# A change to a kernel

A Trainium2 kernel in raw Bass. Each change is traced through the code before it is run; then its result is given, and at the end why.

## The inputs

From the reference program:

~~~python
kernel_name = 'mk_adaln_d1_jaxref_r4_1d2b17'
_drawn_inputs = setup_inputs
def setup_inputs(seed: int=0):
    np.random.seed(seed)
    _w = jnp.asarray
    def _L0_attn_setup():
        import jax, jax.numpy as jnp
        import numpy as np
        HIDDEN = 1024
        HEAD_DIM = 128
        N_Q_HEADS = 32
        N_KV_HEADS = 8
        SLIDING_WINDOW = 256
        ROPE_THETA = 10000.0
        BATCH, SEQ = (1, 512)
        def _rope(t, pos):
            d = t.shape[-1]
            half = d // 2
            inv_freq = ROPE_THETA ** (-jnp.arange(half, dtype=jnp.float32) / half)
            ang = pos[:, None].astype(jnp.float32) * inv_freq[None, :]
            cos = jnp.cos(ang)[None, :, None, :]
            sin = jnp.sin(ang)[None, :, None, :]
            t1, t2 = (t[..., :half], t[..., half:])
            return jnp.concatenate([t1 * cos - t2 * sin, t1 * sin + t2 * cos], axis=-1)
        key = jax.random.key(seed)
        ks = jax.random.split(key, 5)
        w_scale = HIDDEN ** (-0.5)
        return {'x': jax.random.normal(ks[0], (BATCH, SEQ, HIDDEN), jnp.float32), 'wq': jax.random.normal(ks[1], (HIDDEN, N_Q_HEADS * HEAD_DIM), jnp.float32) * w_scale, 'wk': jax.random.normal(ks[2], (HIDDEN, N_KV_HEADS * HEAD_DIM), jnp.float32) * w_scale, 'wv': jax.random.normal(ks[3], (HIDDEN, N_KV_HEADS * HEAD_DIM), jnp.float32) * w_scale, 'wo': jax.random.normal(ks[4], (N_Q_HEADS * HEAD_DIM, HIDDEN), jnp.float32) * w_scale}
    _L0_attn_in = _L0_attn_setup()
    def _L0_ffn_setup():
        import jax, jax.numpy as jnp
        import numpy as np
        N_EXPERTS = 8
        TOP_K = 2
        D_MODEL = 1024
        RANK = 64
        key = jax.random.key(seed)
        k0, k1, k2, k3 = jax.random.split(key, 4)
        inputs = jax.random.normal(k0, (4, 512, D_MODEL), dtype=jnp.float32)
        gate_w = jax.random.normal(k1, (N_EXPERTS, D_MODEL), dtype=jnp.float32) * 0.02
        lora_A = jax.random.normal(k2, (N_EXPERTS, RANK, D_MODEL), dtype=jnp.float32) * 0.02
        lora_B = jax.random.normal(k3, (N_EXPERTS, D_MODEL, RANK), dtype=jnp.float32) * 0.02
        return {'inputs': inputs, 'gate_w': gate_w, 'lora_A': lora_A, 'lora_B': lora_B}
    _L0_ffn_in = _L0_ffn_setup()
    _L0_c = _w((lambda *s: np.random.randn(*s).astype(np.float32) * 0.05)(4, 1024))
    _L0_wmod = _w((lambda *s: np.random.randn(*s).astype(np.float32) * 0.05)(1024, 6 * 1024) * 1024 ** (-0.5))
    _d = {'L0_attn_x': _L0_attn_in['x'], 'L0_attn_wq': _L0_attn_in['wq'], 'L0_attn_wk': _L0_attn_in['wk'], 'L0_attn_wv': _L0_attn_in['wv'], 'L0_attn_wo': _L0_attn_in['wo'], 'L0_ffn_gate_w': _L0_ffn_in['gate_w'], 'L0_ffn_lora_A': _L0_ffn_in['lora_A'], 'L0_ffn_lora_B': _L0_ffn_in['lora_B'], 'L0_c': _L0_c, 'L0_wmod': _L0_wmod}
    _x0 = _d['L0_attn_x']
    _d['L0_attn_x'] = jax.random.normal(jax.random.fold_in(jax.random.key(seed), 1), (4, 512, 1024), dtype=_x0.dtype)
    del _x0
    return _d
def setup_inputs(seed=0):
    import zlib
    import numpy as np
    out = dict(_drawn_inputs(seed))
    spreads = {}
    factors = {'L0_ffn_gate_w': 3.524, 'L0_ffn_lora_A': 3.049, 'L0_ffn_lora_B': 3.055}
    for name, (base, spread) in spreads.items():
        noise = np.random.default_rng([zlib.crc32(name.encode()), seed]).standard_normal(out[name].shape)
        drawn = base * np.exp(spread * noise) if base else spread * noise
        out[name] = jnp.asarray(drawn.astype(out[name].dtype))
    for name, factor in factors.items():
        out[name] = (out[name] * factor).astype(out[name].dtype)
    return out
~~~

## The kernel

This version passes the check below. Parts that the changes do not touch are left out, as marked.

~~~python
from contextlib import ExitStack
import numpy as np
import concourse.bass as bass
from concourse import mybir
F32 = mybir.dt.float32
F32R = mybir.dt.float32r
U32 = mybir.dt.uint32
ALU = mybir.AluOpType
ACT = mybir.ActivationFunctionType
P = 128
BATCH, SEQ, D = 4, 512, 1024
HEADS, KV = 32, 8
GQ = HEADS // KV
HD = 128
WINDOW = 256
KT = D // P
QT = SEQ // P
UNITS = QT * GQ
SCALE = HD ** -0.5
EPS = 1e-5
E, R = 8, 64
ET = E * R // P
TILES = BATCH * QT
FAR = 3.0e38
NEG = -3.0e38
GROUPS = BATCH * KV
NC = 10
FAST_N = 256
LA = 3
LAG = 3
V_TURN = LA + 2
def key_tiles(i):
    return list(range(max(0, i - WINDOW // P), i + 1))
def constants():
    half = HD // 2
    inv = (np.float32(10000.0) ** (-np.arange(half, dtype=np.float32) / np.float32(half))).astype(np.float32)
    ang = inv[:, None] * np.arange(SEQ, dtype=np.float32)[None, :]
    cos, sin = np.cos(ang).astype(np.float32), np.sin(ang).astype(np.float32)
    p, j = np.arange(P)[:, None], np.arange(P)[None, :]
    mask = np.zeros((P, 3 * P), np.float32)
    mask[:, :P][~(j > p)] = NEG
    mask[:, 2 * P:][~(j <= p)] = NEG
    return {
        "cos": np.concatenate([cos, cos]),
        "sin": np.concatenate([-sin, sin]),
        "mask": mask,
        "ident": np.eye(P, dtype=np.float32),
        "iota": np.tile(np.arange(E, dtype=np.float32), (P, 1)),
    }
def adaln_block(nc, x, wq, wk, wv, wo, gate_wT, lora_aT, lora_bT, c, wmod, cos, sin, mask, ident, iota, out):
    x_rows = x.rearrange("b s d -> (b s) d")
    out_rows = out.rearrange("b s d -> (b s) d")
    mod_d = nc.dram_tensor("mod_scratch", (6 * BATCH, D), F32, kind="Internal").ap()
    x1_d = nc.dram_tensor("x1_scratch", (BATCH * SEQ, D), F32, kind="Internal").ap()
    with ExitStack() as top:
        def sb(stack, name, shape, dt=F32):
            return stack.enter_context(nc.sbuf_tensor(name, shape, dt))
        def sem(name):
            return top.enter_context(nc.semaphore(name))
        bank = [top.enter_context(nc.psum_tensor(f"bank{i}", [P, 512], F32)) for i in range(8)]
        ident_t = sb(top, "ident_t", [P, P])
# ... lines 62 to 68 left out
        s_id = sem("s_id")
        def plain(ins):
            return ins.wait_op(s_id, 16, "sem-ge")
        s_wm = [sem(f"s_wm{i}") for i in range(4)]
# ... lines 73 to 77 left out
        LNB = [5, 6, 3, 4, 7]
        LATE = (2, 5, 3, 4)
        LATE_BANK = [7, 5, 7, 5]
        SLICES = len(LATE) * KT
        def late_slice(eng, i):
            part, k = LATE[i // KT], i % KT
            eng.dma_start(acc[:, i % 4, :], wmod[k * P:(k + 1) * P, part * D:(part + 1) * D]).then_inc(s_wp[i % 4], 16)
        def p0_sp(eng):
            eng.dma_start(c_in[:], c.rearrange("b (k p) -> (b k) p", p=P)).then_inc(s_c0, 16)
            eng.dma_start(ident_t[:], ident).then_inc(s_id, 16)
            load_chunk(eng, 0, 5, 0)
            for k in range(KT):
# ... lines 90 to 110 left out
        def p0_act(eng):
            eng.wait_ge(s_c0, 16)
            eng.activation(c_sig[:], c_in[:], ACT.Exp, scale=-1.0).then_inc(s_sig, 1)
            first_chunk(eng, False)
            act_ln_sqrt(eng, 0)
            for j in (0, 1, 2):
                act_chunk(eng, 0, j)
            eng.wait_ge(s_mm0, KT)
            eng.activation(swapped[0][:], bank[2][:], ACT.Copy).then_inc(s_mr0, 1)
            for k in range(KT):
                act_ln_chunk(eng, 0, k, LNB[k % 5])
                if k in (3, 5):
                    act_chunk(eng, 0, 3 if k == 3 else 4)
            act_rope(eng, 0, 0)
            act_chunk(eng, 0, 5)
            for r in range(1, 1 + GQ):
                act_rope(eng, 0, r)
                if r >= 3:
                    q = r - 3
                    eng.wait_ge(s_gs, q + 1)
                    for j in range(4):
                        eng.dma_start(mod_d[LATE[q] * BATCH:(LATE[q] + 1) * BATCH, j * 256:(j + 1) * 256],
                                      mrow[q][32 * j:32 * j + BATCH, :]).then_inc(s_md[q], 16)
            for q in (2, 3):
                eng.wait_ge(s_mm1, KT * (q + 1))
                eng.wait_ge(s_md[q - 2], 64)
                eng.activation(mrow[q % 2][:], bank[LATE_BANK[q]][:, 0:256], ACT.Copy).then_inc(s_mr1, 1)
        def dve_late_gate(eng, q):
            raw = bank[LATE_BANK[q]][:, 0:256]
            eng.wait_ge(s_mm1, KT * (q + 1))
            v = 5 * q
            eng.tensor_scalar(mabs[:], raw, -1.0, None, ALU.mult).then_inc(s_gt, 1)
            eng.tensor_scalar(msgn[:], raw, 0.0, 2.0, ALU.is_ge, ALU.mult).then_inc(s_gt, 1)
            eng.wait_ge(s_gt, v + 2)
            eng.tensor_tensor(mabs[:], mabs[:], raw, ALU.max).then_inc(s_gt, 1)
            eng.tensor_scalar(msgn[:], msgn[:], -1.0, None, ALU.add).then_inc(s_gt, 1)
            eng.wait_ge(s_gt, v + 4)
            eng.tensor_scalar(mabs[:], mabs[:], 0.25, None, ALU.max).then_inc(s_gt, 1)
            eng.wait_ge(s_gt, v + 5)
            eng.tensor_tensor(mrow[q][:], msgn[:], mabs[:], ALU.mult).then_inc(s_gs, 1)
        def dve_late_columns(eng, q):
            s = LATE[q] % 3
            eng.wait_ge(s_mt1, q - 1)
            src = bank[6][:, 0:256].rearrange("p (c j q) -> p j c q", c=2, j=4)
            for j in range(4):
                dst = modT[1][:, :, s, 2 * j:2 * j + 2].rearrange("p b c -> p c b")
                eng.tensor_scalar(dst, src[:, j, :, 0:BATCH], float(s), None, ALU.add).then_inc(s_mod1, 1)
        def p0_dve(eng):
            eng.memset(cT[:], 0.0).then_inc(s_sil, 1)
            eng.wait_ge(s_sig, 1)
            eng.tensor_scalar(c_sig[:], c_sig[:], 1.0, None, ALU.add).then_inc(s_sil, 1)
            eng.wait_ge(s_sil, 2)
            eng.reciprocal(c_sig[:], c_sig[:]).then_inc(s_sil, 1)
            eng.wait_ge(s_sil, 3)
            eng.tensor_tensor(c_in[:], c_in[:], c_sig[:], ALU.mult).then_inc(s_sil, 1)
            eng.wait_ge(s_ct, 1)
            eng.tensor_copy(cT[:, :, 0:BATCH], bank[1][:, 0:KT * BATCH].rearrange("p (b k) -> p k b", b=BATCH)).then_inc(s_ctc, 1)
# ... lines 168 to 171 left out
            for s in range(2):
                for j in range(2):
                    dst = modT[0][:, :, s, 4 * j:4 * j + 4].rearrange("p b c -> p c b")
                    eng.tensor_scalar(dst, src[:, 2 * s + j, :, 0:BATCH], float(s), None, ALU.add).then_inc(s_mod0, 1)
            eng.wait_ge(s_mod0, 4)
            dve_ln_mod(eng, 0)
            for k in range(KT):
                dve_ln_chunk(eng, 0, k)
            eng.wait_ge(s_cst, 48)
            for r in range(1 + GQ):
                dve_rope(eng, 0, r)
                if r in (2, 4):
                    dve_late_gate(eng, r // 2 - 1)
            for q in (2, 3):
                dve_late_columns(eng, q)
            eng.wait_ge(s_mod1, 8)
            eng.wait_ge(s_mm1, SLICES)
            eng.memset(acc[:], 0.0).then_inc(s_acc0, 1)
        def pe_late_slices(eng, first, last):
            for i in range(first, last):
                q, k = divmod(i, KT)
                if k == 0 and q == 0:
                    eng.wait_ge(s_h, KT)
                if k == 0 and q >= 2:
                    eng.wait_ge(s_gs, q - 1)
                eng.wait_ge(s_wp[i % 4], 16 * (i // 4 + 1))
                for j in range(4):
                    m = eng.matmul(bank[LATE_BANK[q]][32 * j:32 * j + 32, 0:256], cT[:, k, :], acc[:, i % 4, j * 256:(j + 1) * 256],
                                   start=k == 0, stop=k == KT - 1)
                m.then_inc(s_mm1, 1)
        def pe_late_turn(eng, q):
            eng.wait_ge(s_mr1, q - 1)
            if q == 3:
                eng.wait_ge(s_mod1, 4)
            for cc in range(2):
                m = eng.transpose(bank[6][:, cc * P:(cc + 1) * P], mrow[q % 2][:, cc * P:(cc + 1) * P], ident_t[:])
            m.then_inc(s_mt1, 1)
        def p0_pe(eng):
            eng.wait_ge(s_id, 16)
            eng.wait_ge(s_sil, 4)
            eng.transpose(bank[1][:, 0:KT * BATCH], c_in[:], ident_t[0:KT * BATCH, 0:KT * BATCH]).then_inc(s_ct, 1)
            eng.wait_ge(s_ctc, 1)
            for k in range(KT):
# ... lines 215 to 227 left out
            for k in range(KT):
# ... lines 229 to 234 left out
                if k == KT - 1:
                    mk.then_inc(s_proj, 1)
                mq = mm3(eng, bank[1][:], sl(w_q, lambda t: t[:, k, 0:HD]), sl(hT, lambda t: t[:, k, :]), k == 0, k == KT - 1)
            mq.then_inc(s_proj, 1)
            pe_late_slices(eng, 0, 4)
            for h in range(1, GQ):
# ... lines 241 to 249 left out
        p1 = ExitStack()
        def sl(pair, f):
            return tuple(f(t) for t in pair)
        def split_pair(stack, name, shape):
            return sb(stack, name + "_hi", shape, F32R), sb(stack, name + "_lo", shape, F32R)
# ... lines 255 to 262 left out
        w_v = split_pair(p1, "w_v", [P, KT, HD])
        hT = split_pair(p1, "hT", [P, KT, SEQ])
        acc = sb(p1, "acc", [P, QT, D])
        stage = [sb(p1, f"stage{i}", [P, 1024]) for i in range(2)]
        swapped = [sb(p1, f"swapped{i}", [P, SEQ]) for i in range(2)]
# ... lines 268 to 271 left out
            cT = sb(a, "cT", [P, KT, 32])
# ... lines 273 to 275 left out
        prob = sb(p1, "prob", [P, GQ, 3 * P])
        cos_t = sb(p1, "cos_t", [P, SEQ])
        sin_t = sb(p1, "sin_t", [P, SEQ])
        mask_t = sb(p1, "mask_t", [P, 3 * P])
        nbias = sb(p1, "nbias", [P, UNITS])
        rowsum = sb(p1, "rowsum", [P, UNITS])
        rrow = sb(p1, "rrow", [P, UNITS])
# ... lines 283 to 295 left out
        s_proj = sem("s_proj")
        s_wo = sem("s_wo")
        s_act = sem("s_act")
        s_dve = sem("s_dve")
        s_swp = sem("s_swp"); s_rs = sem("s_rs"); s_ra = sem("s_ra"); s_rh = sem("s_rh")
        s_qk = sem("s_qk")
        s_vt = sem("s_vt"); s_vh = sem("s_vh"); s_v = sem("s_v")
        s_S = sem("s_S"); s_msk = sem("s_msk"); s_exp = sem("s_exp"); s_rl = sem("s_rl"); s_nrm = [sem(f"s_nrm{h}") for h in range(GQ)]
        s_T = sem("s_T"); s_pth = sem("s_pth"); s_ptl = sem("s_ptl"); s_pv = sem("s_pv"); s_oh = sem("s_oh"); s_ol = sem("s_ol")
# ... lines 305 to 308 left out
        LN_STEPS = 3 * QT + 8
        s_wor = sem("s_wor"); s_st2 = sem("s_st2")
        def bank_free(eng, n, name):
            before = {"Q1": 1, "Q2": 2, "Q3": 3, "V": 4}
            if name in before:
                eng.wait_ge(s_rs, 5 * n + before[name])
        def chunk_source(j, g):
            if j == 0 or j == 5:
                w = wv if j == 0 else wk
                return w[:, bass.ds(g * HD, HD)].rearrange("(k p) n -> p k n", p=P), "p (k n) -> p k n", dict(n=HD)
            if j <= 4:
                k = 2 * (j - 1)
                return wq[k * P:(k + 2) * P, bass.ds(g * GQ * HD, GQ * HD)].rearrange("(k p) n -> p k n", p=P), "p (k n) -> p k n", dict(k=2)
            return wo[bass.ds(g * GQ * HD + (j - 6) * HD, HD), :], None, None
        def load_chunk(eng, slot, j, g):
            src, pat, kw = chunk_source(j, g)
            dst = stage[slot][:]
            if pat:
                dst = dst.rearrange(pat, **kw)
            eng.dma_start(dst, src).then_inc(s_stage[slot], 16)
        def p1_sp(eng):
            with eng.Fori(1, GROUPS) as n:
                for j in range(NC):
                    eng.wait_ge(s_split, 10 * n + j + 1)
                    load_chunk(eng, (1 + j) % 2, j, (n + 1) % KV if j == 5 else n % KV)
        s_hi = sem("s_hi")
        def chunk(j):
# ... lines 336 to 347 left out
            return slot, dst, src
        def act_chunk(eng, n, j):
            slot, dst, src = chunk(j)
            if j == 0:
                eng.wait_ge(s_proj, 6 * n + 1)
            elif j == 5:
                eng.wait_ge(s_proj, 6 * n + 2)
            elif j == 6:
                eng.wait_ge(s_wo, 8 * n + 1)
            eng.wait_ge(s_stage[slot], 16 * (5 * n + (1 + j) // 2 + 1))
            eng.activation(dst[0], src, ACT.Copy).then_inc(s_hi, 1)
        def pool_chunk(eng, n, j):
            slot, dst, src = chunk(j)
            eng.wait_ge(s_hi, 10 * n + j + 2)
            eng.tensor_tensor(dst[1], src, dst[0].bitcast(F32), ALU.subtract).then_inc(s_split, 1)
        def first_chunk(eng, pool):
            slot, dst, src = chunk(5)
            if pool:
                eng.wait_ge(s_hi, 1)
                eng.tensor_tensor(dst[1], src, dst[0].bitcast(F32), ALU.subtract).then_inc(s_split, 1)
            else:
                eng.wait_ge(s_stage[slot], 16)
                eng.activation(dst[0], src, ACT.Copy).then_inc(s_hi, 1)
        def p1_pool(eng):
            first_chunk(eng, True)
            with eng.Fori(0, GROUPS) as n:
                for j in range(NC):
                    pool_chunk(eng, n, j)
        def mm3(eng, o, st, mv_, start, stop):
            eng.matmul(o, st[0], mv_[0], start=start, stop=False)
            eng.matmul(o, st[0], mv_[1], start=False, stop=False)
            return eng.matmul(o, st[1], mv_[0], start=False, stop=stop)
        def pe_project(eng, n, name, w, cols, bk, waits, late=None):
            bank_free(eng, n, name)
            for k in range(KT):
                if k in waits:
                    eng.wait_ge(*waits[k])
                m = mm3(eng, bank[bk][:], sl(w, lambda t: t[:, k, cols]), sl(hT, lambda t: t[:, k, :]), k == 0, k == KT - 1)
                if k == KT - 1:
                    m.then_inc(s_proj, 1)
                if late is not None and k % 4 == 3:
                    pe_late_slices(eng, late + k // 2 - 1, late + k // 2 + 1)
        SBANK = [bank[2], bank[3], bank[4]]
        def pe_wo(eng, n, half):
            t, c = divmod(half, 2)
            if half == 0:
                eng.wait_ge(s_split, 10 * n + 12)
            if c == 0:
                eng.wait_ge(s_ol, QT * n + t + 1)
            if half >= 3:
                eng.wait_ge(s_wor, 8 * n + half - 1)
            for h in range(GQ):
                m = mm3(eng, SBANK[half % 3][:], sl(qo, lambda q: q[:, h, t * P:(t + 1) * P]),
                        sl(w_o, lambda w: w[:, h, c * 512:(c + 1) * 512]), h == 0, h == GQ - 1)
            m.then_inc(s_wo, 1)
        OBANK = [bank[7], bank[1]]
        def pe_scores(eng, n, u):
            i, h = divmod(u, GQ)
            kts = key_tiles(i)
            if i == 0:
                eng.wait_ge(s_qk, 5 * n + 2 + h)
            if u >= 3:
                eng.wait_ge(s_msk, UNITS * n + u - 2)
            cols = max(P * len(kts), FAST_N)
            mm3(eng, SBANK[u % 3][:, 0:cols], sl(qo, lambda q: q[:, h, i * P:(i + 1) * P]),
                sl(kt_, lambda k: k[:, kts[0] * P:kts[0] * P + cols]), True, True).then_inc(s_S, 1)
        def pe_turn(eng, n, u):
            eng.wait_ge(s_nrm[u % GQ], QT * n + u // GQ + 1)
            if u >= 2:
                eng.wait_ge(s_ptl, UNITS * n + u - 1)
            for b in range(len(key_tiles(u // GQ))):
                m = eng.transpose(bank[5 + u % 2][:, b * P:(b + 1) * P], prob[:, u % GQ, b * P:(b + 1) * P], ident_t[:])
            m.then_inc(s_T, 1)
        def pe_values(eng, n, i):
            eng.wait_ge(s_ptl, UNITS * n + GQ * (i + 1))
            if i == 0:
                eng.wait_ge(s_v, n + 2)
            elif i >= 2:
                eng.wait_ge(s_ol, QT * n + i - 1)
            kts = key_tiles(i)
            for b, kt in enumerate(kts):
                m = mm3(eng, OBANK[i % 2][:], sl(v_, lambda v: v[:, kt, :]), sl(pT[i % 2], lambda p: p[:, b, :]), b == 0, b == len(kts) - 1)
            m.then_inc(s_pv, 1)
        K_AT = (1, 2, 3, 5, 7, 12, 13, 14)
        def pe_attention(eng, n, next_k):
            for u in range(UNITS):
                if u + LA < UNITS:
                    pe_scores(eng, n, u + LA)
                if next_k and u in K_AT:
                    k = K_AT.index(u)
                    if k == 0:
                        eng.wait_ge(s_split, 10 * n + 8)
                    m = mm3(eng, bank[0][:], sl(w_k, lambda t: t[:, k, :]), sl(hT, lambda t: t[:, k, :]), k == 0, k == KT - 1)
                    if k == KT - 1:
                        m.then_inc(s_proj, 1)
                pe_turn(eng, n, u)
                if u == 1:
                    eng.wait_ge(s_act, 7 * n + 6)
                    for t in range(QT):
                        m = eng.transpose(bank[7][:, t * P:(t + 1) * P], swapped[1][:, t * P:(t + 1) * P], ident_t[:])
                    m.then_inc(s_vt, 1)
                if u % GQ == 1 and GQ < u < UNITS - GQ:
                    pe_values(eng, n, u // GQ - 1)
            for i in (QT - 2, QT - 1):
                pe_values(eng, n, i)
        def pe_first_k(eng, n, b):
            eng.wait_ge(s_wor, 8 * n + 1)
            eng.wait_ge(s_split, 10 * n + 2)
            for k in range(KT):
                eng.wait_ge(s_h, KT * b + k + 1)
                m = mm3(eng, bank[0][:], sl(w_k, lambda t: t[:, k, :]), sl(hT, lambda t: t[:, k, :]), k == 0, k == KT - 1)
            m.then_inc(s_proj, 1)
        def pe_qv(eng, n):
            for h in range(GQ):
                waits = {2 * q: (s_split, 10 * n + 4 + q) for q in range(4)} if h == 0 else {}
                pe_project(eng, n, f"Q{h}", w_q, slice(h * HD, (h + 1) * HD), 1 - h % 2, waits)
            eng.wait_ge(s_wor, 8 * n + 1)
            for u in range(LA):
                pe_scores(eng, n, u)
            pe_project(eng, n, "V", w_v, slice(0, HD), 1, {})
        def pe_ln_chunk(eng, b1, k, bk, depth=2):
            if k == 0:
                eng.wait_ge(s_xn, QT * b1 + QT)
            if k >= depth:
                eng.wait_ge(s_lna, KT * b1 + k - depth + 1)
            for t in range(QT):
                m = eng.transpose(bank[bk][:, t * P:(t + 1) * P], xb[:, t, k * P:(k + 1) * P], ident_t[:])
            m.then_inc(s_lnT, 1)
# ... lines 476 to 489 left out
        def pe_groups(eng, b):
            with eng.Fori(1, KV) as g:
                n = b * KV + g
                pe_attention(eng, n - 1, True)
                for half in range(8):
                    pe_wo(eng, n - 1, half)
                pe_qv(eng, n)
            pe_attention(eng, b * KV + (KV - 1), False)
        OUT_STEP = {GQ * i + GQ + 1 + LAG: i for i in range(QT - 2)}
        def act_rope(eng, n, r):
            slot = r % 2
            eng.wait_ge(s_dve, 5 * n + r + 1)
            if r >= 2:
                eng.wait_ge(s_qk, 5 * n + r - 1)
            half = HD // 2
            bk = bank[0 if r % 2 == 0 else 1]
            eng.activation(swapped[slot][0:half, :], bk[half:HD, :], ACT.Copy)
            eng.activation(swapped[slot][half:HD, :], bk[0:half, :], ACT.Copy).then_inc(s_act, 1)
            if r:
                act_chunk(eng, n, 5 + r)
            dst = kt_[0][:] if r == 0 else qo[0][:, r - 1, :]
            eng.wait_ge(s_ra, 5 * n + r + 1)
            eng.activation(dst, rotated[slot][:], ACT.Copy).then_inc(s_rh, 1)
        def act_project(eng, n, batch_done=None):
            early = 2 if batch_done is None else 4
            for j in range(early):
                act_chunk(eng, n, j)
            act_rope(eng, n, 0)
            for j in range(early, 6):
                act_chunk(eng, n, j)
            if batch_done is not None:
                act_store_x1(eng, batch_done)
            for r in range(1, 1 + GQ):
                act_rope(eng, n, r)
        def act_attention(eng, n, b):
            for s in range(UNITS + LAG):
                if s == LA:
                    eng.wait_ge(s_proj, 6 * n + 7)
                    eng.wait_ge(s_qk, 5 * n + 4)
                    eng.activation(swapped[1][:], bank[1][:], ACT.Copy).then_inc(s_act, 1)
                if s == V_TURN:
                    eng.wait_ge(s_vt, n + 1)
                    eng.activation(v_[0][:], bank[7][:].rearrange("p (t d) -> p t d", d=HD), ACT.Copy).then_inc(s_act, 1)
                u = s - LAG
                if 0 <= u < UNITS:
                    i, h = divmod(u, GQ)
                    eng.wait_ge(s_T, UNITS * n + u + 1)
                    if h == 0 and i >= 2:
                        eng.wait_ge(s_pv, QT * n + i - 1)
                    if u == 0:
                        eng.wait_ge(s_x1, 16 * QT * b + 16)
                        eng.wait_ge(s_st2, STATS2 * b)
                    nk = len(key_tiles(i))
                    eng.activation(pT[i % 2][0][:, 0:nk, h * P:(h + 1) * P],
                                   bank[5 + u % 2][:, 0:nk * P].rearrange("p (b q) -> p b q", q=P), ACT.Copy).then_inc(s_pth, 1)
                if s < UNITS:
                    w = P * len(key_tiles(s // GQ))
                    tile = prob[:, s % GQ, 0:w]
                    eng.wait_ge(s_msk, UNITS * n + s + 1)
                    eng.activation(tile, tile, ACT.Exp, bias=nbias[:, s:s + 1], scale=-1.0,
                                   accum_out=rowsum[:, s:s + 1]).then_inc(s_exp, 1)
                if s in OUT_STEP:
                    act_outputs(eng, n, OUT_STEP[s])
            for i in (QT - 2, QT - 1):
                act_outputs(eng, n, i)
        def act_outputs(eng, n, i):
            eng.wait_ge(s_pv, QT * n + i + 1)
            eng.activation(qo[0][:, :, i * P:(i + 1) * P], OBANK[i % 2][:].rearrange("p (h q) -> p h q", q=P), ACT.Copy).then_inc(s_oh, 1)
        def act_load_x(eng, b, tiles):
            for t in tiles:
                eng.dma_start(xb[:, t, :], x_rows[bass.ds(b * SEQ + t * P, P), :]).then_inc(s_xb[t], 16)
        def act_ln_sqrt(eng, b1):
            eng.wait_ge(s_ln, LN_STEPS * b1 + LN_VAR)
            eng.activation(lnv[:, 1, :], lnv[:, 0, :], ACT.Sqrt).then_inc(s_sq, 1)
        def act_ln_chunk(eng, b1, k, bk):
            eng.wait_ge(s_lnT, KT * b1 + k + 1)
            if k == 0:
                eng.wait_ge(s_mc1, b1 + 1)
            if k >= 2:
                eng.wait_ge(s_h, KT * b1 + k - 1)
            eng.activation(rotated[k % 2][:], bank[bk][:], ACT.Identity, bias=modcur[:, 0, 0, k:k + 1],
                           scale=modcur[:, 0, 1, k:k + 1]).then_inc(s_lna, 1)
            eng.wait_ge(s_lna, KT * b1 + k + 1)
            eng.activation(hT[0][:, k, :], rotated[k % 2][:], ACT.Copy).then_inc(s_lnh, 1)
        def p1_act(eng):
            last = BATCH - 1
# ... lines 576 to 587 left out
        def act_groups(eng, b):
            with eng.Fori(1, KV) as g:
                n = b * KV + g
                act_attention(eng, n - 1, b)
                act_project(eng, n)
            act_attention(eng, b * KV + (KV - 1), b)
        def act_load_ga(eng, b):
            eng.dma_start(ga_t[:], mod_d[bass.ds(2 * BATCH + b, 1), :].broadcast_to([P, D])).then_inc(s_ga, 16)
        def act_store_x1(eng, b):
            for t in range(QT):
                eng.wait_ge(s_fin, 2 * QT * b + 2 * t + 2)
                eng.dma_start(x1_d[bass.ds(b * SEQ + t * P, P), :], xb[:, t, :]).then_inc(s_x1, 16)
        LN_VAR = 3 * QT + 1
        def dve_rope(eng, n, r):
            slot = r % 2
            bk = bank[0 if r % 2 == 0 else 1]
            eng.wait_ge(s_proj, 6 * n + 2 + r)
            eng.tensor_tensor(rotated[slot][:], bk[:], cos_t[:], ALU.mult).then_inc(s_dve, 1)
            eng.wait_ge(s_act, 7 * n + r + 1)
            eng.tensor_tensor(swapped[slot][:], swapped[slot][:], sin_t[:], ALU.mult).then_inc(s_rs, 1)
            eng.wait_ge(s_rs, 5 * n + r + 1)
            eng.wait_ge(s_dve, 5 * n + r + 1)
            eng.tensor_tensor(rotated[slot][:], rotated[slot][:], swapped[slot][:], ALU.add).then_inc(s_ra, 1)
            eng.wait_ge(s_rh, 5 * n + r + 1)
            eng.wait_ge(s_ra, 5 * n + r + 1)
            hi, lo = (kt_[0][:], kt_[1][:]) if r == 0 else (qo[0][:, r - 1, :], qo[1][:, r - 1, :])
            eng.tensor_tensor(lo, rotated[slot][:], hi.bitcast(F32), ALU.subtract).then_inc(s_qk, 1)
        def dve_wo(eng, n, half):
            t, cc = divmod(half, 2)
            eng.wait_ge(s_wo, 8 * n + half + 2)
            a = acc[:, t, cc * 512:(cc + 1) * 512]
            eng.tensor_tensor(a, SBANK[half % 3][:], a, ALU.add).then_inc(s_wor, 1)
        def dve_outputs(eng, n, i):
            eng.wait_ge(s_oh, QT * n + i + 1)
            o = OBANK[i % 2][:].rearrange("p (h q) -> p h q", q=P)
            eng.tensor_tensor(qo[1][:, :, i * P:(i + 1) * P], o, qo[0][:, :, i * P:(i + 1) * P].bitcast(F32),
                              ALU.subtract).then_inc(s_ol, 1)
        def dve_attention(eng, n):
            for s in range(UNITS + LAG):
                if s < UNITS:
                    w = P * len(key_tiles(s // GQ))
                    eng.wait_ge(s_S, UNITS * n + s + 1)
                    if s >= GQ:
                        eng.wait_ge(s_T, UNITS * n + s - GQ + 1)
                    plain(eng.tensor_tensor_reduce(prob[:, s % GQ, 0:w], SBANK[s % 3][:, 0:w], mask_t[:, 3 * P - w:3 * P], -SCALE, FAR,
                                             ALU.add, ALU.min, nbias[:, s:s + 1])).then_inc(s_msk, 1)
                if 1 <= s < UNITS + 1:
                    eng.wait_ge(s_exp, UNITS * n + s)
                    eng.reciprocal(rrow[:, s - 1:s], rowsum[:, s - 1:s]).then_inc(s_rl, 1)
                u = s - LAG
                if 0 <= u < UNITS:
                    i, h = divmod(u, GQ)
                    nk = len(key_tiles(i))
                    eng.wait_ge(s_pth, UNITS * n + u + 1)
                    hi, lo = (p[:, 0:nk, h * P:(h + 1) * P] for p in pT[i % 2])
                    eng.tensor_tensor(lo, bank[5 + u % 2][:, 0:nk * P].rearrange("p (b q) -> p b q", q=P), hi.bitcast(F32),
                                      ALU.subtract).then_inc(s_ptl, 1)
                if 1 <= s < UNITS + 1:
                    eng.wait_ge(s_rl, UNITS * n + s)
                    tile = prob[:, (s - 1) % GQ, 0:P * len(key_tiles((s - 1) // GQ))]
                    eng.tensor_scalar(tile, tile, rrow[:, s - 1:s], None, ALU.mult).then_inc(s_nrm[(s - 1) % GQ], 1)
                if s == V_TURN:
                    eng.wait_ge(s_act, 7 * n + 7)
                    eng.tensor_tensor(v_[1][:], bank[7][:].rearrange("p (t d) -> p t d", d=HD), v_[0][:].bitcast(F32),
                                      ALU.subtract).then_inc(s_v, 1)
                if s - 1 in OUT_STEP:
                    dve_outputs(eng, n, OUT_STEP[s - 1])
            for i in (QT - 2, QT - 1):
                dve_outputs(eng, n, i)
        def ln_ops(eng, xt, st, mv_, lv, steps, base, semaphore, ntile, wait_x, wait_sq, fill):
            cnt = [0]
            def do(ins):
                cnt[0] += 1
                ins.then_inc(semaphore, 1)
            def after():
                eng.wait_ge(semaphore, base + cnt[0])
# ... lines 664 to 681 left out
        def dve_ln_mod(eng, b):
            eng.tensor_copy(modcur[:, 0, :, :], modT[0][:, bass.ds(b, 1), :, :].rearrange("p o s k -> p (o s) k")).then_inc(s_mc1, 1)
        def dve_ln_stats(eng, b1, xloads, fill):
            ln_ops(eng, lambda t: xb[:, t, :], stats, mv, lnv, LN_STEPS, LN_STEPS * b1, s_ln, QT,
                   lambda t: eng.wait_ge(s_xb[t], 16 * xloads), lambda: eng.wait_ge(s_sq, b1 + 1), fill)
        def dve_ln_normalise(eng, b1):
            for t in range(QT):
                eng.tensor_scalar(xb[:, t, :], xb[:, t, :], lnv[:, 3, t:t + 1], lnv[:, 5, t:t + 1], ALU.mult, ALU.add).then_inc(s_xn, 1)
        def dve_ln_chunk(eng, b1, k):
            eng.wait_ge(s_lnh, KT * b1 + k + 1)
            eng.tensor_tensor(hT[1][:, k, :], rotated[k % 2][:], hT[0][:, k, :].bitcast(F32), ALU.subtract).then_inc(s_h, 1)
        def p1_dve(eng):
            last = BATCH - 1
# ... lines 695 to 721 left out
        def dve_groups(eng, b):
            with eng.Fori(1, KV) as g:
                n = b * KV + g
                dve_attention(eng, n - 1)
                eng.wait_ge(s_acc0, b + 1)
                dve_wo(eng, n - 1, 0)
                dve_rope(eng, n, 0)
                for half in range(1, 8):
                    dve_wo(eng, n - 1, half)
                for r in range(1, 1 + GQ):
                    dve_rope(eng, n, r)
            dve_attention(eng, b * KV + (KV - 1))
        def dve_residual(eng, b, t, xloads):
            if t == 0:
                eng.wait_ge(s_ga, 16 * b + 16)
            eng.wait_ge(s_wor, 8 * (KV * (b + 1) - 1) + 2 * t + 3)
            eng.tensor_tensor(acc[:, t, :], acc[:, t, :], ga_t[:], ALU.mult).then_inc(s_fin, 1)
            eng.wait_ge(s_fin, 2 * QT * b + 2 * t + 1)
            eng.wait_ge(s_xb[t], 16 * xloads)
            eng.tensor_tensor(xb[:, t, :], xb[:, t, :], acc[:, t, :], ALU.add).then_inc(s_fin, 1)
# ... lines 742 to 778 left out
        LAST = GROUPS - 1
        CHAIN = 8
        GATE = 2 * QT + 11
        def sp_x1(eng, t):
            if t == BATCH - 1:
                eng.wait_ge(s_x3, 16 * QT)
            else:
                eng.wait_ge(s_x1, 16 * QT * (t + 1) + 16)
            eng.dma_start(x1s[t % 2][:], x1_d[t * SEQ:(t + 1) * SEQ, :].rearrange("(i p) d -> p i d", p=P)).then_inc(u_x[t % 2], 16)
        def sp_gb(eng, t):
            eng.dma_start(gb[t % 2][:], mod_d[5 * BATCH + t:5 * BATCH + t + 1, :].broadcast_to([P, D])).then_inc(u_gb[t % 2], 16)
# ... lines 790 to 823 left out
        def act_sqrt2(eng, r):
            cols = slice(0, QT * (BATCH - 1)) if r == 0 else slice(QT * (BATCH - 1), QT * BATCH)
            eng.wait_ge(u_ln, CHAIN * r + 1)
            eng.activation(lnv2[:, 1, cols], lnv2[:, 0, cols], ACT.Sqrt).then_inc(u_sq, 1)
        def act_normalise2(eng, t):
            eng.wait_ge(u_x[t % 2], 16 * (t // 2 + 1))
            eng.wait_ge(u_ln, CHAIN if t < BATCH - 1 else 2 * CHAIN)
            if t:
                eng.wait_ge(u_lnT, KT * t)
            for i in range(QT):
                g = t * QT + i
                ins = eng.activation(xn[:, i, :], x1s[t % 2][:, i, :], ACT.Identity, bias=lnv2[:, 5, g:g + 1], scale=lnv2[:, 3, g:g + 1])
            ins.then_inc(u_xn, 1)
        def act_ln2_chunk(eng, t, k):
            v = KT * t + k
            eng.wait_ge(u_lnT, v + 1)
            if v >= 2:
                eng.wait_ge(u_h2, v - 1)
            eng.activation(hf[k % 2][:], bank[6 + k % 2][:], ACT.Identity, bias=modT[1][:, t, 0, k:k + 1],
                           scale=modT[1][:, t, 1, k:k + 1]).then_inc(u_aff, 1)
            eng.wait_ge(u_aff, v + 1)
            eng.activation(h2_hi[k][:], hf[k % 2][:], ACT.Copy).then_inc(u_lnh, 1)
        def act_a_hi(eng, c):
            eng.activation(aT_hi[:, 2 * c:2 * c + 2, :], a_raw[:, 2 * c:2 * c + 2, :], ACT.Copy).then_inc(u_ah, 1)
        def act_u(eng, t, i):
            g = t * QT + i
            eng.wait_ge(u_TU, g + 1)
            if g >= 3:
                eng.wait_ge(u_Y, 2 * (g - 2))
            eng.activation(usT[g % 3][0][:], bank[5][:].rearrange("p (c q) -> p c q", q=P), ACT.Copy).then_inc(u_uh, 1)
# ... lines 854 to 902 left out
        def dve_stats2(eng, t, src, dst, base):
            eng.wait_ge(s_st2, base)
            plain(eng.bn_stats(st2[:, t, 0, :], src[:, 0:512])).then_inc(s_st2, 1)
            eng.bn_stats(st2[:, t, 1, :], src[:, 512:1024]).then_inc(s_st2, 1)
            eng.wait_ge(s_st2, base + 2)
            plain(eng.bn_aggr(dst, st2[:, t, :, :].rearrange("p a s -> p (a s)"))).then_inc(s_st2, 1)
# ... lines 909 to 929 left out
        def dve_h2(eng, t, k):
            eng.wait_ge(u_lnh, KT * t + k + 1)
            eng.tensor_tensor(h2_lo[k][:], hf[k % 2][:], h2_hi[k][:].bitcast(F32), ALU.subtract).then_inc(u_h2, 1)
# ... lines 933 to 935 left out
            def do(ins):
                cnt[0] += 1
                ins.then_inc(u_gate, 1)
            def after():
                eng.wait_ge(u_gate, base + cnt[0])
# ... lines 941 to 965 left out
        def dve_us(eng, t, i):
            g = t * QT + i
            eng.wait_ge(u_U, g + 1)
            if g >= 2:
                eng.wait_ge(u_TU, g - 1)
            eng.tensor_tensor(us[i % 2][:], bank[2 + i % 2][:].rearrange("p (e r) -> p e r", r=R),
                              wfull[:, i, :].unsqueeze(2).broadcast_to([P, E, R]), ALU.mult).then_inc(u_us, 1)
        def dve_u(eng, t, i):
            g = t * QT + i
            eng.wait_ge(u_uh, g + 1)
            eng.tensor_tensor(usT[g % 3][1][:], bank[5][:].rearrange("p (c q) -> p c q", q=P), usT[g % 3][0][:].bitcast(F32),
                              ALU.subtract).then_inc(u_ul, 1)
        def dve_y(eng, t, i, half):
            g = t * QT + i
            cs = slice(half * 512, (half + 1) * 512)
            eng.wait_ge(u_gb[t % 2], 16 * (t // 2 + 1))
            eng.wait_ge(u_Y, 2 * g + half + 1)
            if g >= 2:
                eng.wait_ge(u_out[i % 2], 16 * (g // 2))
            y = yo[i % 2][:, cs]
            eng.tensor_tensor(y, bank[half][:], gb[t % 2][:, cs], ALU.mult).then_inc(u_y, 1)
            if g == TILES - 1:
                eng.wait_ge(u_y, 2 * g + half + 1)
                eng.tensor_tensor(y, y, x1s[t % 2][:, i, cs], ALU.add).then_inc(u_yl, 1)
# ... lines 990 to 1024 left out
        def pe_ln2_chunk(eng, t, k):
            v = KT * t + k
            if k == 0:
                eng.wait_ge(u_xn, t + 1)
                if t == 0:
                    eng.wait_ge(s_ptl, UNITS * GROUPS)
                    eng.wait_ge(s_ol, QT * GROUPS)
            if v >= 2:
                eng.wait_ge(u_aff, v - 1)
            for i in range(QT):
                m = eng.transpose(bank[6 + k % 2][:, i * P:(i + 1) * P], xn[:, i, k * P:(k + 1) * P], ident_t[:])
            m.then_inc(u_lnT, 1)
        def pe_gate(eng, t, k):
            eng.wait_ge(u_h2, KT * t + k + 1)
            if k == 0:
                if t:
                    eng.wait_ge(u_us, QT * t)
                else:
                    eng.wait_ge(s_wor, 8 * LAST + 7)
                    eng.wait_ge(u_gl, 1)
            m = mm3(eng, bank[4][0:E, :], sl(gT, lambda g: g[:, k, :]), (h2_hi[k][:], h2_lo[k][:]), k == 0, k == KT - 1)
            if k == KT - 1:
                m.then_inc(u_G, 1)
# ... lines 1048 to 1063 left out
        def pe_turn_u(eng, t, i):
            g = t * QT + i
            eng.wait_ge(u_us, g + 1)
            if g:
                eng.wait_ge(u_ul, g)
            for cc in range(ET):
                m = eng.transpose(bank[5][:, cc * P:(cc + 1) * P], us[i % 2][:, 2 * cc:2 * cc + 2, :].rearrange("p e r -> p (e r)"), ident_t[:])
            m.then_inc(u_TU, 1)
        def pe_down(eng, t, i, half):
            g = t * QT + i
            if g == 0:
                eng.wait_ge(u_bl, ET)
            if half == 0:
                eng.wait_ge(u_ul, g + 1)
            if g:
                eng.wait_ge(u_y, 2 * (g - 1) + half + 1)
            ds_ = slice(half * 512, (half + 1) * 512)
            for cc in range(ET):
                m = mm3(eng, bank[half][:], sl(usT[g % 3], lambda u: u[:, cc, :]), (bT_hi[:, cc, ds_], bT_lo[:, cc, ds_]), cc == 0, cc == ET - 1)
            m.then_inc(u_Y, 1)
# ... lines 1084 to 1107 left out
        def _(eng):
            p0_sp(eng)
            p1_sp(eng)
            p2_sp(eng)
        @block.gpsimd
        def _(eng):
            eng.sem_inc(s_split, 1)
            p1_pool(eng)
            p2_pool(eng)
        @block.scalar
        def _(eng):
            eng.sem_inc(s_x1, 16)
            act_load_x(eng, 0, range(QT))
            p0_act(eng)
            p1_act(eng)
            p2_act(eng)
        @block.vector
        def _(eng):
            eng.sem_inc(s_v, 1)
            eng.sem_inc(s_wor, 1)
            p0_dve(eng)
            p1_dve(eng)
            p2_dve(eng)
        @block.tensor
        def _(eng):
            eng.sem_inc(s_proj, 1)
            eng.sem_inc(s_wo, 1)
            p0_pe(eng)
            p1_pe(eng)
            p2_pe(eng)
_INS = {"L0_attn_x": "x", "L0_attn_wq": "wq", "L0_attn_wk": "wk", "L0_attn_wv": "wv", "L0_attn_wo": "wo",
        "L0_ffn_gate_w": "gate_wT", "L0_ffn_lora_A": "lora_aT", "L0_ffn_lora_B": "lora_bT", "L0_c": "c", "L0_wmod": "wmod"}
def turned(name, a):
    if name == "gate_wT":
        return np.ascontiguousarray(a.T.reshape(KT, P, E).transpose(1, 0, 2))
    if name == "lora_aT":
        return np.ascontiguousarray(a.reshape(E * R, D).T.reshape(KT, P, E * R).transpose(1, 0, 2))
    if name == "lora_bT":
        return np.ascontiguousarray(a.transpose(0, 2, 1).reshape(ET, P, D).transpose(1, 0, 2))
    return np.ascontiguousarray(a)
def kernel(**inputs):
# ... lines 1149 to 1153 left out
    for name, a in given.items():
        arrays[f"in_{name}"] = a
        args[name] = nc.dram_tensor(f"in_{name}", a.shape, mybir.dt.from_np(a.dtype), kind="ExternalInput").ap()
    args["out"] = nc.dram_tensor("out", (BATCH, SEQ, D), F32, kind="ExternalOutput").ap()
# ... lines 1158 to 1161 left out
~~~

## The check

Each version is built for the chip and then run in the instruction-level simulator with its race detector on. The run must end, and the outputs must be finite and agree with the reference within bounds. A version can fail by a data race, a semaphore race, a deadlock, NaN or inf, wrong values, a read of memory that it has not written, or a refusal by the build. The simulator fills memory that was never written with NaN and refuses most reads of bytes that still belong to an earlier tile.

## Change 1, to the kernel above

~~~diff
--- before.py
+++ after.py
@@ -29,6 +29,8 @@
 LA = 3
 LAG = 3
 V_TURN = LA + 2
+EARLY = 2
+V_SPLIT = 5
 def key_tiles(i):
     return list(range(max(0, i - WINDOW // P), i + 1))
 def constants():
@@ -373,6 +375,8 @@
             with eng.Fori(0, GROUPS) as n:
                 for j in range(NC):
                     pool_chunk(eng, n, j)
+                for u in range(UNITS):
+                    pool_normalise(eng, n, u)
         def mm3(eng, o, st, mv_, start, stop):
             eng.matmul(o, st[0], mv_[0], start=start, stop=False)
             eng.matmul(o, st[0], mv_[1], start=False, stop=False)
@@ -428,11 +432,15 @@
             for b, kt in enumerate(kts):
                 m = mm3(eng, OBANK[i % 2][:], sl(v_, lambda v: v[:, kt, :]), sl(pT[i % 2], lambda p: p[:, b, :]), b == 0, b == len(kts) - 1)
             m.then_inc(s_pv, 1)
-        K_AT = (1, 2, 3, 5, 7, 12, 13, 14)
+        K_AT = (0, 1, 2, 3, 5, 7, 12, 13)
         def pe_attention(eng, n, next_k):
             for u in range(UNITS):
-                if u + LA < UNITS:
-                    pe_scores(eng, n, u + LA)
+                pe_turn(eng, n, u)
+                if u == 1:
+                    eng.wait_ge(s_act, 7 * n + 6)
+                    for t in range(QT):
+                        m = eng.transpose(bank[7][:, t * P:(t + 1) * P], swapped[1][:, t * P:(t + 1) * P], ident_t[:])
+                    m.then_inc(s_vt, 1)
                 if next_k and u in K_AT:
                     k = K_AT.index(u)
                     if k == 0:
@@ -440,12 +448,8 @@
                     m = mm3(eng, bank[0][:], sl(w_k, lambda t: t[:, k, :]), sl(hT, lambda t: t[:, k, :]), k == 0, k == KT - 1)
                     if k == KT - 1:
                         m.then_inc(s_proj, 1)
-                pe_turn(eng, n, u)
-                if u == 1:
-                    eng.wait_ge(s_act, 7 * n + 6)
-                    for t in range(QT):
-                        m = eng.transpose(bank[7][:, t * P:(t + 1) * P], swapped[1][:, t * P:(t + 1) * P], ident_t[:])
-                    m.then_inc(s_vt, 1)
+                if u + LA < UNITS:
+                    pe_scores(eng, n, u + LA)
                 if u % GQ == 1 and GQ < u < UNITS - GQ:
                     pe_values(eng, n, u // GQ - 1)
             for i in (QT - 2, QT - 1):
@@ -462,9 +466,14 @@
                 waits = {2 * q: (s_split, 10 * n + 4 + q) for q in range(4)} if h == 0 else {}
                 pe_project(eng, n, f"Q{h}", w_q, slice(h * HD, (h + 1) * HD), 1 - h % 2, waits)
             eng.wait_ge(s_wor, 8 * n + 1)
-            for u in range(LA):
+            for u in range(EARLY):
                 pe_scores(eng, n, u)
-            pe_project(eng, n, "V", w_v, slice(0, HD), 1, {})
+            bank_free(eng, n, "V")
+            for k in range(KT):
+                if k == V_SPLIT:
+                    pe_scores(eng, n, EARLY)
+                m = mm3(eng, bank[1][:], sl(w_v, lambda t: t[:, k, :]), sl(hT, lambda t: t[:, k, :]), k == 0, k == KT - 1)
+            m.then_inc(s_proj, 1)
         def pe_ln_chunk(eng, b1, k, bk, depth=2):
             if k == 0:
                 eng.wait_ge(s_xn, QT * b1 + QT)
@@ -498,18 +507,29 @@
         OUT_STEP = {GQ * i + GQ + 1 + LAG: i for i in range(QT - 2)}
         def act_rope(eng, n, r):
             slot = r % 2
-            eng.wait_ge(s_dve, 5 * n + r + 1)
+            eng.wait_ge(s_proj, 6 * n + 2 + r)
             if r >= 2:
                 eng.wait_ge(s_qk, 5 * n + r - 1)
             half = HD // 2
             bk = bank[0 if r % 2 == 0 else 1]
             eng.activation(swapped[slot][0:half, :], bk[half:HD, :], ACT.Copy)
             eng.activation(swapped[slot][half:HD, :], bk[0:half, :], ACT.Copy).then_inc(s_act, 1)
-            if r:
+            if 1 <= r < GQ:
                 act_chunk(eng, n, 5 + r)
+            if r == GQ:
+                for u in range(EARLY):
+                    act_exp(eng, n, u)
             dst = kt_[0][:] if r == 0 else qo[0][:, r - 1, :]
             eng.wait_ge(s_ra, 5 * n + r + 1)
             eng.activation(dst, rotated[slot][:], ACT.Copy).then_inc(s_rh, 1)
+            if r == GQ - 1:
+                act_chunk(eng, n, NC - 1)
+        def act_exp(eng, n, u):
+            w = P * len(key_tiles(u // GQ))
+            tile = prob[:, u % GQ, 0:w]
+            eng.wait_ge(s_msk, UNITS * n + u + 1)
+            eng.activation(tile, tile, ACT.Exp, bias=nbias[:, u:u + 1], scale=-1.0,
+                           accum_out=rowsum[:, u:u + 1]).then_inc(s_exp, 1)
         def act_project(eng, n, batch_done=None):
             early = 2 if batch_done is None else 4
             for j in range(early):
@@ -542,12 +562,8 @@
                     nk = len(key_tiles(i))
                     eng.activation(pT[i % 2][0][:, 0:nk, h * P:(h + 1) * P],
                                    bank[5 + u % 2][:, 0:nk * P].rearrange("p (b q) -> p b q", q=P), ACT.Copy).then_inc(s_pth, 1)
-                if s < UNITS:
-                    w = P * len(key_tiles(s // GQ))
-                    tile = prob[:, s % GQ, 0:w]
-                    eng.wait_ge(s_msk, UNITS * n + s + 1)
-                    eng.activation(tile, tile, ACT.Exp, bias=nbias[:, s:s + 1], scale=-1.0,
-                                   accum_out=rowsum[:, s:s + 1]).then_inc(s_exp, 1)
+                if EARLY <= s < UNITS:
+                    act_exp(eng, n, s)
                 if s in OUT_STEP:
                     act_outputs(eng, n, OUT_STEP[s])
             for i in (QT - 2, QT - 1):
@@ -601,13 +617,20 @@
         def dve_rope(eng, n, r):
             slot = r % 2
             bk = bank[0 if r % 2 == 0 else 1]
+            if r == GQ:
+                for u in range(EARLY):
+                    dve_mask(eng, n, u)
             eng.wait_ge(s_proj, 6 * n + 2 + r)
+            eng.wait_ge(s_act, 7 * n + r + 1)
             eng.tensor_tensor(rotated[slot][:], bk[:], cos_t[:], ALU.mult).then_inc(s_dve, 1)
-            eng.wait_ge(s_act, 7 * n + r + 1)
             eng.tensor_tensor(swapped[slot][:], swapped[slot][:], sin_t[:], ALU.mult).then_inc(s_rs, 1)
             eng.wait_ge(s_rs, 5 * n + r + 1)
             eng.wait_ge(s_dve, 5 * n + r + 1)
             eng.tensor_tensor(rotated[slot][:], rotated[slot][:], swapped[slot][:], ALU.add).then_inc(s_ra, 1)
+            if r == GQ:
+                for u in range(EARLY):
+                    dve_recip(eng, n, u)
+                dve_mask(eng, n, EARLY)
             eng.wait_ge(s_rh, 5 * n + r + 1)
             eng.wait_ge(s_ra, 5 * n + r + 1)
             hi, lo = (kt_[0][:], kt_[1][:]) if r == 0 else (qo[0][:, r - 1, :], qo[1][:, r - 1, :])
@@ -622,18 +645,26 @@
             o = OBANK[i % 2][:].rearrange("p (h q) -> p h q", q=P)
             eng.tensor_tensor(qo[1][:, :, i * P:(i + 1) * P], o, qo[0][:, :, i * P:(i + 1) * P].bitcast(F32),
                               ALU.subtract).then_inc(s_ol, 1)
+        def dve_mask(eng, n, u):
+            w = P * len(key_tiles(u // GQ))
+            eng.wait_ge(s_S, UNITS * n + u + 1)
+            if u >= GQ:
+                eng.wait_ge(s_T, UNITS * n + u - GQ + 1)
+            plain(eng.tensor_tensor_reduce(prob[:, u % GQ, 0:w], SBANK[u % 3][:, 0:w], mask_t[:, 3 * P - w:3 * P], -SCALE, FAR,
+                                     ALU.add, ALU.min, nbias[:, u:u + 1])).then_inc(s_msk, 1)
+        def dve_recip(eng, n, u):
+            eng.wait_ge(s_exp, UNITS * n + u + 1)
+            eng.reciprocal(rrow[:, u:u + 1], rowsum[:, u:u + 1]).then_inc(s_rl, 1)
+        def pool_normalise(eng, n, u):
+            eng.wait_ge(s_rl, UNITS * n + u + 1)
+            tile = prob[:, u % GQ, 0:P * len(key_tiles(u // GQ))]
+            plain(eng.tensor_scalar(tile, tile, rrow[:, u:u + 1], None, ALU.mult)).then_inc(s_nrm[u % GQ], 1)
         def dve_attention(eng, n):
-            for s in range(UNITS + LAG):
+            for s in range(EARLY + 1, UNITS + LAG):
                 if s < UNITS:
-                    w = P * len(key_tiles(s // GQ))
-                    eng.wait_ge(s_S, UNITS * n + s + 1)
-                    if s >= GQ:
-                        eng.wait_ge(s_T, UNITS * n + s - GQ + 1)
-                    plain(eng.tensor_tensor_reduce(prob[:, s % GQ, 0:w], SBANK[s % 3][:, 0:w], mask_t[:, 3 * P - w:3 * P], -SCALE, FAR,
-                                             ALU.add, ALU.min, nbias[:, s:s + 1])).then_inc(s_msk, 1)
-                if 1 <= s < UNITS + 1:
-                    eng.wait_ge(s_exp, UNITS * n + s)
-                    eng.reciprocal(rrow[:, s - 1:s], rowsum[:, s - 1:s]).then_inc(s_rl, 1)
+                    dve_mask(eng, n, s)
+                if s < UNITS + 1:
+                    dve_recip(eng, n, s - 1)
                 u = s - LAG
                 if 0 <= u < UNITS:
                     i, h = divmod(u, GQ)
@@ -642,10 +673,6 @@
                     hi, lo = (p[:, 0:nk, h * P:(h + 1) * P] for p in pT[i % 2])
                     eng.tensor_tensor(lo, bank[5 + u % 2][:, 0:nk * P].rearrange("p (b q) -> p b q", q=P), hi.bitcast(F32),
                                       ALU.subtract).then_inc(s_ptl, 1)
-                if 1 <= s < UNITS + 1:
-                    eng.wait_ge(s_rl, UNITS * n + s)
-                    tile = prob[:, (s - 1) % GQ, 0:P * len(key_tiles((s - 1) // GQ))]
-                    eng.tensor_scalar(tile, tile, rrow[:, s - 1:s], None, ALU.mult).then_inc(s_nrm[(s - 1) % GQ], 1)
                 if s == V_TURN:
                     eng.wait_ge(s_act, 7 * n + 7)
                     eng.tensor_tensor(v_[1][:], bank[7][:].rearrange("p (t d) -> p t d", d=HD), v_[0][:].bitcast(F32),
~~~

### Trace

**Step 1. The hunks, in order.**
- Constants: `EARLY = 2`, `V_SPLIT = 5`.
- Pool: 16 `pool_normalise` calls follow the ten chunks; `prob`, `rrow`, `s_rl`, `s_nrm`.
- `K_AT` and `pe_attention`: turn, V turn, K product, then scores `u + LA`; banks 0, 2 to 7.
- `pe_qv`: scores 0 and 1, then V in bank 1 with score 2 before k = 5.
- `act_rope`: waits on `s_proj` instead of `s_dve`; chunk 9 moves into r = 3; exps 0 and 1 go into r = 4.
- `act_attention`: exps start at s = 2.
- `dve_rope`: waits on `s_act` before the cosine product; r = 4 gains masks 0 and 1, reciprocals 0 and 1, and mask 2.
- `dve_attention`: starts at s = 3; the multiply by `rrow` moves to Pool.

**Step 2. Semaphore numbers of the projections.** `s_proj` starts at 1. K, Q0 to Q3 and V of group n bring it to 6n+2, 6n+3 to 6n+6, and 6n+7. The new ACT wait `6 * n + 2 + r` is therefore exactly rope r's projection. For r = 4 and n = 1 it is 12, which is Q3. The split V loop increments once, as `pe_project` did, and the count closes.

**Step 3. Do ACT and DVE now read one PSUM bank together?** ACT copies both halves and increments `s_act` on the second. DVE waits for 7n+r+1 before its read of `bk`. The Trainium skill's PSUM page makes even read against read a collision, and this wait prevents it. The bank is reused after `s_rs`, incremented by the DVE instruction after the cosine product; the VectorE page says that a next op starts only when the pipe is empty. V waits for 5n+4, rope 3's value, before writing bank 1.

**Step 4. Is `swapped` rewritten too early in steady state?** At r = 2 to 4 the wait `5 * n + r - 1` on `s_qk` covers rope r-2. At r = 0, DVE's rope 4 of group n-1 precedes masks that ACT has already awaited. At r = 1, `s_vt` was awaited before the V copy out of bank 7. No early overwrite remains.

**Step 5. Can rope 4 stall in a steady group, say n = 1?** DVE waits for `s_S` 17 and 18. PE issues those scores after Q3; they need `s_qk` 7 and 8, which come from ropes 1 and 2. ACT copies bank 0 before its exps, so DVE gets `s_act` 12. DVE then reaches `s_ra` 10, and ACT's exps need only masks 17 and 18. Reciprocals need `s_exp` 17 and 18, and mask 2 needs `s_S` 19. PE issues that score inside V once `s_rs` is 9 and `s_qk` is 9, both from rope 3. There is no cycle.

**Step 6. Pool and the chunks.** After chunk j, `s_split` is 10n+j+3. ACT's order stays 6, 7, 8, 9, so `s_hi` keeps its meaning. Chunk 9 needs neither exp nor mask. Pool then waits on `s_rl` 16n+1 to 16n+16, while the next group's ACT chunks come after attention n. `prob`, `rrow` and the output are all SBUF, which is legal for Pool. The reciprocal finishes before `s_rl`, and PE waits on `s_nrm` before the turn. Each Pool core writes only its own partitions, and no Pool core reads another core's share.

**Step 7. Attention order.** Scores 3 now follow turn 0. Turn 0 needs normalisation 0 only, and DVE has already issued reciprocal 0. Score u+3 waits for `s_msk` 16n+u+1. For u = 12 the last score is 15, and u = 13 to 15 add none. Mask s waits for `s_T` 16n+s-3, which is turn s-4. For mask 15 that is turn 11, issued before score 15. K has eight entries, the last at u = 13, so bank 0 is finished once. This closes.

**Step 8. Who owns the bytes of `prob` at n = 0?** Early work is not restricted to n ≥ 1: `p0_dve` calls `dve_rope(eng, 0, r)` for every r, so r = 4 now writes `prob[:, 0]`, `prob[:, 1]` and `prob[:, 2]`, 128 columns each, plus `nbias`.
The allocation line is `cT = sb(a, "cT", [P, KT, 32])`, indented under another stack `a`. The following `prob = sb(p1, ...)` is back at the outer level. The printed shape of this code is a scoped scratch stack that ends before `prob` is allocated, so `prob` takes the bytes that `a` gave back. Lines 268 to 275 are partly left out, so the exact offsets are not certain.

**Step 9. Sizes of the candidates.** `prob` is 4 · 384 · 4 = 6144 B per partition. `cT` is 8 · 32 · 4 = 1024 B. The uses of `mrow[0]`, `mrow[1]`, `mabs` and `msgn` show 256 fp32 each, 4096 B together. `c_in` and `c_sig` would be 512 B each. If all are in `a`, the total is 6144 B, exactly `prob`. The three masks write bytes 0 to 511, 1536 to 2047 and 3072 to 3583. A 1024 B `cT` at offset 0 or at 1024 is hit; a row buffer around 3072 is hit as well.

**Step 10. Is the scratch dead by then?** In the old order, yes: `p0_dve` ran all ropes, both gates and both column steps, waited for `s_mm1` 32 (`SLICES`), and only afterwards came the first mask in `dve_attention`. That wait also ends every read of `cT`.
In the new order the masks precede `dve_late_gate(eng, 1)`, which comes after rope 4 and makes `s_gs` 2. PE slices 24 to 31 wait for exactly that value (`q >= 2`, `s_gs` ≥ q-1 with q = 3), then read `cT[:, k, :]`. Masks 0 and 1 of group 0 are therefore written while those reads are still to come. ACT's DMA of `mrow[0]`, which waits only for `s_gs` 1, may also still be reading. The moved masks wait only on `s_S` (and `s_id`), neither of which puts them after those slices or that DMA.

**Step 11. Could group 0 stop first?** DVE at rope 4 needs `s_S` 1 to 3. If `p0_pe` issues its scores only after slice 24, PE waits for `s_gs` 2 and DVE waits for PE, a cycle. If the scores precede V, as in `pe_qv` before the change, there is no such cycle. Lines 241 to 249, which decide this, are left out.

**Step 12. Weighing.** Steady groups close. Group 0 does not: the moved masks lose the `s_mm1` 32 wait that protected the phase 0 scratch under `prob`. With scores before V, the forecast is an unordered DVE write against PE and DMA reads of the same SBUF bytes. Wrong modulation values would follow from it but be met later. The alternative is the cycle of step 11, which depends on the unseen order. The data race is the first forecast, since the printed `pe_qv` pattern favours early scores.

Verdict before the run: it fails with a data race (chance of passing: 22 in 100).

### Result

The version failed with a data race.

~~~text
RaceCondition: Single-core race (core 0)
READ(cT) without proper synchronization with prior op WRITE(prob) which is DVE instruction #67, but this READ is only synchronized with DVE instructions through #64.
Prior Instruction I-2013 : DVE TENSOR_TENSOR_REDUCE_ADD_MIN wait:S[s_id]>=16 out=[dt.float32@prob_set+384:[[1536, 128], [1, 128]], dt.float32@nbias_set+1:[[16, 128], [1, 1]]] in=[dt.float32@bank3_set:[[512, 128], [1, 128]], dt.float32@mask_t_set+256:[[384, 128], [1, 128]], 300000000000000000000000000000000000000, -0.08838834764831845] isa_opcode=174 verify=True op_name=TENSOR_TENSOR_REDUCE_ADD_MIN rd1_en=True subdim=0 shape=CustomDveShape.TTSS imm2=0.0 row=1 perf_max=0 stateful=False 
Current Instruction I-4143 :  PE Matmult wait:S[s_wp0]>=96 out=[dt.float32@bank7_set:[[512, 32], [1, 256]]] in=[dt.float32@acc_set:[[4096, 128], [1, 256]], dt.float32@cT_set+128:[[256, 128], [1, 32]]] start_tensor_calc=False stop_tensor_calc=False tile_size=(128, 32) tile_position=(0, 0) 
~~~

## Trying a fix

Steps 8 to 10 found this fault. The DVE write at `prob_set+384` with `nbias_set+1` is mask 1 of group 0. The PE read at `cT_set+128`, `s_wp0` at 96, is late slice 20, k = 4. PE is ordered only through DVE #64, not #67. Group 0 needs its masks after the last slice.

~~~diff
--- before.py
+++ after.py
@@ -127,5 +127,5 @@
             act_chunk(eng, 0, 5)
             for r in range(1, 1 + GQ):
-                act_rope(eng, 0, r)
+                act_rope(eng, 0, r, early=False)
                 if r >= 3:
                     q = r - 3
@@ -138,4 +138,6 @@
                 eng.wait_ge(s_md[q - 2], 64)
                 eng.activation(mrow[q % 2][:], bank[LATE_BANK[q]][:, 0:256], ACT.Copy).then_inc(s_mr1, 1)
+            for u in range(EARLY):
+                act_exp(eng, 0, u)
         def dve_late_gate(eng, q):
             raw = bank[LATE_BANK[q]][:, 0:256]
@@ -182,5 +184,5 @@
             eng.wait_ge(s_cst, 48)
             for r in range(1 + GQ):
-                dve_rope(eng, 0, r)
+                dve_rope(eng, 0, r, early=False)
                 if r in (2, 4):
                     dve_late_gate(eng, r // 2 - 1)
@@ -190,4 +192,9 @@
             eng.wait_ge(s_mm1, SLICES)
             eng.memset(acc[:], 0.0).then_inc(s_acc0, 1)
+            for u in range(EARLY):
+                dve_mask(eng, 0, u)
+            for u in range(EARLY):
+                dve_recip(eng, 0, u)
+            dve_mask(eng, 0, EARLY)
         def pe_late_slices(eng, first, last):
             for i in range(first, last):
@@ -506,5 +513,5 @@
             pe_attention(eng, b * KV + (KV - 1), False)
         OUT_STEP = {GQ * i + GQ + 1 + LAG: i for i in range(QT - 2)}
-        def act_rope(eng, n, r):
+        def act_rope(eng, n, r, early=True):
             slot = r % 2
             eng.wait_ge(s_proj, 6 * n + 2 + r)
@@ -517,5 +524,5 @@
             if 1 <= r < GQ:
                 act_chunk(eng, n, 5 + r)
-            if r == GQ:
+            if early and r == GQ:
                 for u in range(EARLY):
                     act_exp(eng, n, u)
@@ -615,8 +622,8 @@
                 eng.dma_start(x1_d[bass.ds(b * SEQ + t * P, P), :], xb[:, t, :]).then_inc(s_x1, 16)
         LN_VAR = 3 * QT + 1
-        def dve_rope(eng, n, r):
+        def dve_rope(eng, n, r, early=True):
             slot = r % 2
             bk = bank[0 if r % 2 == 0 else 1]
-            if r == GQ:
+            if early and r == GQ:
                 for u in range(EARLY):
                     dve_mask(eng, n, u)
@@ -628,5 +635,5 @@
             eng.wait_ge(s_dve, 5 * n + r + 1)
             eng.tensor_tensor(rotated[slot][:], rotated[slot][:], swapped[slot][:], ALU.add).then_inc(s_ra, 1)
-            if r == GQ:
+            if early and r == GQ:
                 for u in range(EARLY):
                     dve_recip(eng, n, u)
~~~

Masks 0 to 2 of group 0 now follow `s_mm1` at 32, so every read of `cT` is over. The wait on `s_mt1` also covers `mrow` and, through ACT's `s_md` waits, its DMAs. Exps and reciprocals keep their counts, and rope 4 reaches gate 1 without a score. Later groups keep the early order. No space is added. The remaining risk is a second fault in the left-out batch boundaries or in Pool's new work; success is likelier. Chance of passing: 75 in 100.

The patched version passed the check.

The run confirms that group 0's masks, placed after `eng.wait_ge(s_mm1, SLICES)`, remove the race, and that no second fault shows in the simulator; the patched version was not run on a chip. The patch cures the fault. It gives up the early masks, exps and reciprocals in group 0 alone and leaves later groups as the change made them. That the left-out batch boundaries need nothing was a guess, which the pass supports. No hunk was tested alone.

## Why change 1 failed

The deciding rule comes from the code and the message: a write over reused bytes must wait for another engine's last read of the old buffer. Before the change the first mask came in `dve_attention`, after `eng.wait_ge(s_mm1, SLICES)`. A chip could be harmed as well (not run): the Trainium skill's overview page calls unsynchronised concurrent access to the same memory a real hazard, and late slices would multiply mask results.

The trace in hindsight. Step 10 decided it: the moved masks lose the `s_mm1` 32 wait. It named slices 24 to 31; the reported read is earlier, slice 20, which needs only `s_gs` 1. Step 3 is false where it says "a next op starts only when the pipe is empty": the VectorE page adds that a next op that is not held starts earlier. Steps 8, 9 and 11 rested on left-out lines. The result settles the overlap and fits step 9's `cT` at 1024, since k = 4 then starts at byte 1536. It rules out step 11's cycle for scores 0 and 1; score 2 stays open. The `mrow[0]` DMA hazard of step 10 is absent from the patched version: its masks follow `s_mod1` 8, which depends on `s_md[0]` 64.

To carry over. When work is moved earlier into a helper that a prologue also calls, check for the prologue call which wait used to precede the moved writes, and whether their buffer reuses scratch that another engine or a DMA may still read or write.
